# Splitting the late-phase FFN and projection matmuls on TensorE into two 64-column pieces

A Trainium2 kernel in raw Bass, reviewed for correctness before it was run.

## The reference

~~~python
import numpy as np
import jax
import jax.numpy as jnp
def _softmax(x, axis=-1):
    return jax.nn.softmax(x, axis=axis)
def _gelu(x):
    return jax.nn.gelu(x, approximate=True)
def _silu(x):
    return jax.nn.silu(x)
def _sigmoid(x):
    return jax.nn.sigmoid(x)
def _layernorm(x, axis=-1, eps=1e-05):
    m = jnp.mean(x, axis=axis, keepdims=True)
    v = jnp.var(x, axis=axis, keepdims=True)
    return (x - m) / jnp.sqrt(v + eps)
def _scatter_add(tgt, idx, src, axis=0):
    return tgt.at[idx].add(src)
def _segment_sum(src, seg, n):
    return jax.ops.segment_sum(src, seg, n)
kernel_name = 'mk_recurrent_d1_jaxref_r4_1ce301'
def setup_inputs(seed: int=0):
    np.random.seed(seed)
    _w = jnp.asarray
    def _L0_attn_setup():
        import jax, jax.numpy as jnp
        import numpy as np
        HEADS = 16
        BIAS_STRENGTH = 0.1
        LN_EPS = 1e-05
        def _layernorm(x, gamma, beta):
            mu = jnp.mean(x, axis=-1, keepdims=True)
            var = jnp.mean((x - mu) ** 2, axis=-1, keepdims=True)
            return (x - mu) * jax.lax.rsqrt(var + LN_EPS) * gamma + beta
        def _spatial_bias(spatial_centers, N, dtype):
            diff = spatial_centers[:, None, :] - spatial_centers[None, :, :]
            dist = jnp.sqrt(jnp.sum(diff * diff, axis=-1))
            max_dist = jnp.max(dist)
            core = jnp.where(max_dist > 1e-06, -dist / max_dist, 0.0) * BIAS_STRENGTH
            P = spatial_centers.shape[0]
            bias = jnp.zeros((N, N), dtype=dtype)
            return bias.at[1:P + 1, 1:P + 1].set(core.astype(dtype))
        key = jax.random.key(seed)
        ks = jax.random.split(key, 4)
        B, N, D, P = (2, 512, 256, 256)
        return {'x': jax.random.normal(ks[0], (B, N, D), dtype=jnp.float32), 'W_qkv': jax.random.normal(ks[1], (3 * D, D), dtype=jnp.float32) * D ** (-0.5), 'W_proj': jax.random.normal(ks[2], (D, D), dtype=jnp.float32) * D ** (-0.5), 'b_proj': jnp.zeros((D,), dtype=jnp.float32), 'ln_gamma': jnp.ones((D,), dtype=jnp.float32), 'ln_beta': jnp.zeros((D,), dtype=jnp.float32), 'spatial_centers': jax.random.uniform(ks[3], (P, 2), dtype=jnp.float32)}
    _L0_attn_in = _L0_attn_setup()
    def _L0_ffn_setup():
        import jax, jax.numpy as jnp
        import numpy as np
        DIM = 256
        DEPTH = 2
        HEADS = 8
        DIM_HEAD = 64
        WINDOW = 128
        INNER = HEADS * DIM_HEAD
        HID = int(DIM * 4 * 2 / 3)
        B, N = (2, 2048)
        QK_SCALE = 8.0
        def shift_token(t):
            t1, t2 = jnp.split(t, 2, axis=-1)
            t2 = jnp.pad(t2, ((0, 0), (1, 0), (0, 0)))[:, :-1]
            return jnp.concatenate([t1, t2], axis=-1)
        def l2norm(t):
            return t / jnp.clip(jnp.linalg.norm(t, axis=-1, keepdims=True), 1e-12)
        def rotate_half(x):
            x1, x2 = jnp.split(x, 2, axis=-1)
            return jnp.concatenate([-x2, x1], axis=-1)
        def rotary_xpos(q, k):
            n = q.shape[-2]
            half_idx = jnp.arange(0, DIM_HEAD, 2, dtype=jnp.float32)
            inv_freq = 1.0 / 10000.0 ** (half_idx / DIM_HEAD)
            t = jnp.arange(n, dtype=jnp.float32)
            freqs = t[:, None] * inv_freq[None, :]
            freqs = jnp.concatenate([freqs, freqs], axis=-1)
            base = (half_idx + 0.4 * DIM_HEAD) / (1.4 * DIM_HEAD)
            power = (t - n // 2) / float(WINDOW // 2)
            scale = base[None, :] ** power[:, None]
            scale = jnp.concatenate([scale, scale], axis=-1)
            cos, sin = (jnp.cos(freqs), jnp.sin(freqs))
            q = q * cos * scale + rotate_half(q) * sin * scale
            k = k * cos / scale + rotate_half(k) * sin / scale
            return (q, k)
        def local_attention(q, k, v):
            b, h, n, d = q.shape
            w = n // WINDOW
            bq = q.reshape(b, h, w, WINDOW, d) * QK_SCALE
            bk = k.reshape(b, h, w, WINDOW, d)
            bv = v.reshape(b, h, w, WINDOW, d)
            def look_around(t):
                p = jnp.pad(t, ((0, 0), (0, 0), (1, 0), (0, 0), (0, 0)))
                return jnp.concatenate([p[:, :, :w], p[:, :, 1:]], axis=3)
            bk, bv = (look_around(bk), look_around(bv))
            bt = jnp.arange(n).reshape(w, WINDOW)
            btp = jnp.pad(bt, ((1, 0), (0, 0)), constant_values=-1)
            btk = jnp.concatenate([btp[:w], btp[1:]], axis=1)
            sim = jnp.einsum('bhwid,bhwjd->bhwij', bq, bk)
            i = bt[:, :, None]
            j = btk[:, None, :]
            mask = (i < j) | (i > j + WINDOW) | (j == -1)
            sim = jnp.where(mask, -jnp.finfo(sim.dtype).max, sim)
            attn = jax.nn.softmax(sim, axis=-1)
            out = jnp.einsum('bhwij,bhwjd->bhwid', attn, bv)
            return out.reshape(b, h, n, d)
        def _layer(x, wqkv, qs, ksc, wo, lg, lb, w1, b1, w2, b2):
            b, n, _ = x.shape
            h = shift_token(x)
            qkv = h @ wqkv
            q, k, v = jnp.split(qkv, 3, axis=-1)
            to_heads = lambda t: t.reshape(b, n, HEADS, DIM_HEAD).transpose(0, 2, 1, 3)
            q, k, v = (to_heads(q), to_heads(k), to_heads(v))
            q = l2norm(q) * qs
            k = l2norm(k) * ksc
            q, k = rotary_xpos(q, k)
            o = local_attention(q, k, v)
            o = o.transpose(0, 2, 1, 3).reshape(b, n, INNER)
            x = x + o @ wo
            h = shift_token(x)
            mu = h.mean(-1, keepdims=True)
            var = h.var(-1, keepdims=True)
            h = (h - mu) / jnp.sqrt(var + 1e-05) * lg + lb
            h = h @ w1 + b1
            a, g = jnp.split(h, 2, axis=-1)
            h = a * jax.nn.gelu(g, approximate=False)
            x = x + h @ w2 + b2
            return x
        key = jax.random.key(seed)
        ks = jax.random.split(key, 6)
        return {'x': jax.random.normal(ks[0], (B, N, DIM), jnp.float32), 'wqkv': jax.random.normal(ks[1], (DEPTH, DIM, 3 * INNER), jnp.float32) * 0.02, 'q_scale': jnp.ones((DEPTH, DIM_HEAD), jnp.float32), 'k_scale': jnp.ones((DEPTH, DIM_HEAD), jnp.float32), 'wo': jax.random.normal(ks[2], (DEPTH, INNER, DIM), jnp.float32) * 0.02, 'ln_g': jnp.ones((DEPTH, DIM), jnp.float32), 'ln_b': jnp.zeros((DEPTH, DIM), jnp.float32), 'w1': jax.random.normal(ks[3], (DEPTH, DIM, 2 * HID), jnp.float32) * 0.02, 'b1': jnp.zeros((DEPTH, 2 * HID), jnp.float32), 'w2': jax.random.normal(ks[4], (DEPTH, HID, DIM), jnp.float32) * 0.02, 'b2': jnp.zeros((DEPTH, DIM), jnp.float32)}
    _L0_ffn_in = _L0_ffn_setup()
    _d = {'L0_attn_x': _L0_attn_in['x'], 'L0_attn_W_qkv': _L0_attn_in['W_qkv'], 'L0_attn_W_proj': _L0_attn_in['W_proj'], 'L0_attn_b_proj': _L0_attn_in['b_proj'], 'L0_attn_ln_gamma': _L0_attn_in['ln_gamma'], 'L0_attn_ln_beta': _L0_attn_in['ln_beta'], 'L0_attn_spatial_centers': _L0_attn_in['spatial_centers'], 'L0_ffn_wqkv': _L0_ffn_in['wqkv'], 'L0_ffn_q_scale': _L0_ffn_in['q_scale'], 'L0_ffn_k_scale': _L0_ffn_in['k_scale'], 'L0_ffn_wo': _L0_ffn_in['wo'], 'L0_ffn_ln_g': _L0_ffn_in['ln_g'], 'L0_ffn_ln_b': _L0_ffn_in['ln_b'], 'L0_ffn_w1': _L0_ffn_in['w1'], 'L0_ffn_b1': _L0_ffn_in['b1'], 'L0_ffn_w2': _L0_ffn_in['w2'], 'L0_ffn_b2': _L0_ffn_in['b2']}
    _x0 = _d['L0_attn_x']
    _d['L0_attn_x'] = jax.random.normal(jax.random.fold_in(jax.random.key(seed), 1), (2, 2048, 256), dtype=_x0.dtype)
    del _x0
    return _d
def reference(L0_attn_x, L0_attn_W_qkv, L0_attn_W_proj, L0_attn_b_proj, L0_attn_ln_gamma, L0_attn_ln_beta, L0_attn_spatial_centers, L0_ffn_wqkv, L0_ffn_q_scale, L0_ffn_k_scale, L0_ffn_wo, L0_ffn_ln_g, L0_ffn_ln_b, L0_ffn_w1, L0_ffn_b1, L0_ffn_w2, L0_ffn_b2):
    def _L0_attn_ref(x, W_qkv, W_proj, b_proj, ln_gamma, ln_beta, spatial_centers):
        import jax, jax.numpy as jnp
        import numpy as np
        HEADS = 16
        BIAS_STRENGTH = 0.1
        LN_EPS = 1e-05
        def _layernorm(x, gamma, beta):
            mu = jnp.mean(x, axis=-1, keepdims=True)
            var = jnp.mean((x - mu) ** 2, axis=-1, keepdims=True)
            return (x - mu) * jax.lax.rsqrt(var + LN_EPS) * gamma + beta
        def _spatial_bias(spatial_centers, N, dtype):
            diff = spatial_centers[:, None, :] - spatial_centers[None, :, :]
            dist = jnp.sqrt(jnp.sum(diff * diff, axis=-1))
            max_dist = jnp.max(dist)
            core = jnp.where(max_dist > 1e-06, -dist / max_dist, 0.0) * BIAS_STRENGTH
            P = spatial_centers.shape[0]
            bias = jnp.zeros((N, N), dtype=dtype)
            return bias.at[1:P + 1, 1:P + 1].set(core.astype(dtype))
        B, N, D = x.shape
        H = HEADS
        hd = D // H
        scale = hd ** (-0.5)
        qkv = jnp.einsum('bnd,ed->bne', x, W_qkv)
        qkv = qkv.reshape(B, N, 3, H, hd).transpose(2, 0, 3, 1, 4)
        q, k, v = (qkv[0], qkv[1], qkv[2])
        attn = jnp.einsum('bhnd,bhmd->bhnm', q, k) * scale
        P = spatial_centers.shape[0]
        if N >= P + 1:
            attn = attn + _spatial_bias(spatial_centers, N, x.dtype)[None, None]
        attn = jax.nn.softmax(attn, axis=-1)
        out = jnp.einsum('bhnm,bhmd->bhnd', attn, v)
        out = out.transpose(0, 2, 1, 3).reshape(B, N, D)
        out = jnp.einsum('bnd,ed->bne', out, W_proj) + b_proj
        return out + _layernorm(x, ln_gamma, ln_beta)
    def _L0_ffn_ref(x, wqkv, q_scale, k_scale, wo, ln_g, ln_b, w1, b1, w2, b2):
        import jax, jax.numpy as jnp
        import numpy as np
        DIM = 256
        DEPTH = 2
        HEADS = 8
        DIM_HEAD = 64
        WINDOW = 128
        INNER = HEADS * DIM_HEAD
        HID = int(DIM * 4 * 2 / 3)
        B, N = (2, 2048)
        QK_SCALE = 8.0
        def shift_token(t):
            t1, t2 = jnp.split(t, 2, axis=-1)
            t2 = jnp.pad(t2, ((0, 0), (1, 0), (0, 0)))[:, :-1]
            return jnp.concatenate([t1, t2], axis=-1)
        def l2norm(t):
            return t / jnp.clip(jnp.linalg.norm(t, axis=-1, keepdims=True), 1e-12)
        def rotate_half(x):
            x1, x2 = jnp.split(x, 2, axis=-1)
            return jnp.concatenate([-x2, x1], axis=-1)
        def rotary_xpos(q, k):
            n = q.shape[-2]
            half_idx = jnp.arange(0, DIM_HEAD, 2, dtype=jnp.float32)
            inv_freq = 1.0 / 10000.0 ** (half_idx / DIM_HEAD)
            t = jnp.arange(n, dtype=jnp.float32)
            freqs = t[:, None] * inv_freq[None, :]
            freqs = jnp.concatenate([freqs, freqs], axis=-1)
            base = (half_idx + 0.4 * DIM_HEAD) / (1.4 * DIM_HEAD)
            power = (t - n // 2) / float(WINDOW // 2)
            scale = base[None, :] ** power[:, None]
            scale = jnp.concatenate([scale, scale], axis=-1)
            cos, sin = (jnp.cos(freqs), jnp.sin(freqs))
            q = q * cos * scale + rotate_half(q) * sin * scale
            k = k * cos / scale + rotate_half(k) * sin / scale
            return (q, k)
        def local_attention(q, k, v):
            b, h, n, d = q.shape
            w = n // WINDOW
            bq = q.reshape(b, h, w, WINDOW, d) * QK_SCALE
            bk = k.reshape(b, h, w, WINDOW, d)
            bv = v.reshape(b, h, w, WINDOW, d)
            def look_around(t):
                p = jnp.pad(t, ((0, 0), (0, 0), (1, 0), (0, 0), (0, 0)))
                return jnp.concatenate([p[:, :, :w], p[:, :, 1:]], axis=3)
            bk, bv = (look_around(bk), look_around(bv))
            bt = jnp.arange(n).reshape(w, WINDOW)
            btp = jnp.pad(bt, ((1, 0), (0, 0)), constant_values=-1)
            btk = jnp.concatenate([btp[:w], btp[1:]], axis=1)
            sim = jnp.einsum('bhwid,bhwjd->bhwij', bq, bk)
            i = bt[:, :, None]
            j = btk[:, None, :]
            mask = (i < j) | (i > j + WINDOW) | (j == -1)
            sim = jnp.where(mask, -jnp.finfo(sim.dtype).max, sim)
            attn = jax.nn.softmax(sim, axis=-1)
            out = jnp.einsum('bhwij,bhwjd->bhwid', attn, bv)
            return out.reshape(b, h, n, d)
        def _layer(x, wqkv, qs, ksc, wo, lg, lb, w1, b1, w2, b2):
            b, n, _ = x.shape
            h = shift_token(x)
            qkv = h @ wqkv
            q, k, v = jnp.split(qkv, 3, axis=-1)
            to_heads = lambda t: t.reshape(b, n, HEADS, DIM_HEAD).transpose(0, 2, 1, 3)
            q, k, v = (to_heads(q), to_heads(k), to_heads(v))
            q = l2norm(q) * qs
            k = l2norm(k) * ksc
            q, k = rotary_xpos(q, k)
            o = local_attention(q, k, v)
            o = o.transpose(0, 2, 1, 3).reshape(b, n, INNER)
            x = x + o @ wo
            h = shift_token(x)
            mu = h.mean(-1, keepdims=True)
            var = h.var(-1, keepdims=True)
            h = (h - mu) / jnp.sqrt(var + 1e-05) * lg + lb
            h = h @ w1 + b1
            a, g = jnp.split(h, 2, axis=-1)
            h = a * jax.nn.gelu(g, approximate=False)
            x = x + h @ w2 + b2
            return x
        for l in range(DEPTH):
            x = _layer(x, wqkv[l], q_scale[l], k_scale[l], wo[l], ln_g[l], ln_b[l], w1[l], b1[l], w2[l], b2[l])
        return x
    x = L0_attn_x
    xn = _layernorm(x, axis=-1)
    s = _L0_attn_ref(xn, L0_attn_W_qkv, L0_attn_W_proj, L0_attn_b_proj, L0_attn_ln_gamma, L0_attn_ln_beta, L0_attn_spatial_centers)
    g = _silu(_L0_ffn_ref(xn, L0_ffn_wqkv, L0_ffn_q_scale, L0_ffn_k_scale, L0_ffn_wo, L0_ffn_ln_g, L0_ffn_ln_b, L0_ffn_w1, L0_ffn_b1, L0_ffn_w2, L0_ffn_b2))
    x = x + s * g
    return x
_drawn_inputs = setup_inputs
def setup_inputs(seed=0):
    import zlib
    import numpy as np
    out = dict(_drawn_inputs(seed))
    spreads = {'L0_attn_b_proj': (0.0, 0.1),
     'L0_attn_ln_gamma': (1.0, 0.2),
     'L0_attn_ln_beta': (0.0, 0.1),
     'L0_ffn_q_scale': (1.0, 0.6),
     'L0_ffn_k_scale': (1.0, 0.6),
     'L0_ffn_ln_g': (1.0, 0.6),
     'L0_ffn_ln_b': (0.0, 0.8),
     'L0_ffn_b1': (0.0, 0.8),
     'L0_ffn_b2': (0.0, 0.1)}
    factors = {'L0_attn_spatial_centers': 8.0,
     'L0_ffn_wqkv': 4.309,
     'L0_ffn_wo': 4.217,
     'L0_ffn_w1': 2.759,
     'L0_ffn_w2': 2.755}
    for name, (base, spread) in spreads.items():
        noise = np.random.default_rng([zlib.crc32(name.encode()), seed]).standard_normal(out[name].shape)
        drawn = base * np.exp(spread * noise) if base else spread * noise
        out[name] = jnp.asarray(drawn.astype(out[name].dtype))
    for name, factor in factors.items():
        out[name] = (out[name] * factor).astype(out[name].dtype)
    return out
~~~

## The kernel before

This version passed the check below.

Parts that the change does not touch are left out, as marked.

~~~python
from contextlib import ExitStack
import numpy as np
import concourse.bass as bass
from concourse import mybir
P = 128
F32 = mybir.dt.float32
BF16 = mybir.dt.bfloat16
ALU = mybir.AluOpType
ACT = mybir.ActivationFunctionType
AX = mybir.AxisListType
RMAX = bass.bass_isa.ReduceOp.max
BANK = 512
B, N, D = 2, 2048, 256
T = B * N
HEADS, HD = 16, 16
SCALE = float(HD) ** -0.5
PTS = 256
LN_EPS = 1e-5
CHUNK = 512
NCHUNK = T // CHUNK
JT = CHUNK // P
NMB = 2 * D // P
QC = N // CHUNK
KB = N // P
STEPS = B * QC * KB
GROUPS = B * QC
PARTS = 3
TERM_ROWS = 6 * HD
SHIFT_ROWS = 2
CT = 32
AUG = TERM_ROWS + SHIFT_ROWS
LEAD = KB + 10
MSTEP = 13
PRING = 16
SRING = 3
ST_USES = STEPS + GROUPS
PAIRS = STEPS // 2
PV_USES = KB // 4 * 2
PVH = GROUPS * PV_USES
VW = 32
LAYERS = 2
WINDOW = 128
NWIN = N // WINDOW
LH, LD = 8, 64
INNER = LH * LD
PAIR = P // LD
NPAIR = LH // PAIR
HID = int(D * 4 * 2 / 3)
HB = 6
FULL = HID // P
REST = HID - FULL * P
SHARED = 2 * FULL
SHARED_ROWS = 64 + REST
PLAIN_SPOT = ((2, 0), (2, 1), (3, 0), (3, 1), (3, 2))
U_WAITS = {0: 2, 2: 3, 3: 4, 4: 6}
HIDDEN_COLS = SHARED * P + SHARED_ROWS
QK_SCALE = 8.0
NORM_MIN = 1e-12
MASKED = 1e25
ITEMS = LAYERS * B
DIST_MIN = 1e-6
BIAS_STRENGTH = 0.1
PV_PLAN = {10: (0, 0, 0), 12: (0, 0, 1), 14: (0, 4, 0), 0: (-1, 4, 1),
           2: (-1, 8, 0), 4: (-1, 8, 1), 6: (-1, 12, 0), 7: (-1, 12, 1)}
HALF = CHUNK // 2
SUMS_STEP = 7
FIRST_STEP = 9
def build(nc, x, wqkT, wvT, wpT, b_proj, gamma, beta, centers, centersT, wqkv, qk_gain, qk_gain_swapped, rotary,
          wo, ln_gain, ln_bias, w1, b1, w2, b2, out):
    xT_dram = nc.dram_tensor("xT_scratch", (2, P, T), F32, kind="Internal").ap()
    q_dram = nc.dram_tensor("q_parts", (HEADS, HD, PARTS, T), BF16, kind="Internal").ap()
    k_dram = nc.dram_tensor("k_parts", (HEADS, HD, PARTS, T), BF16, kind="Internal").ap()
    res_dram = nc.dram_tensor("res_scratch", (T, D), F32, kind="Internal").ap()
    acc_dram = nc.dram_tensor("acc_scratch", (B, HEADS, P, N), F32, kind="Internal").ap()
    with ExitStack() as top:
        def sem(name):
            return top.enter_context(nc.semaphore(name))
        banks = top.enter_context(nc.psum_tensor("banks", [P, 8, BANK], F32))
        def keep(name, shape, dt):
            return top.enter_context(nc.sbuf_tensor(name, shape, dt))
        ident = keep("ident", [P, P], F32)
        identb = keep("identb", [P, P], BF16)
        wqkv_sb = keep("wqkv_sb", [P, LAYERS, 2, 3 * INNER], F32)
        w1_sb = keep("w1_sb", [P, LAYERS, 2, HIDDEN_COLS], F32)
        w2_sb = keep("w2_sb", [P, LAYERS, HB, D], F32)
        wp_sb = keep("wp_sb", [P, 2, D], F32)
        b1_sb = keep("b1_sb", [P, LAYERS, SHARED + 1], F32)
        b2_sb = keep("b2_sb", [P, LAYERS, 2], F32)
        lng_sb = keep("lng_sb", [P, LAYERS, 2], F32)
        lnb_sb = keep("lnb_sb", [P, LAYERS, 2], F32)
        gains = keep("gains", [P, LAYERS, 4, LD], F32)
        early = ExitStack()
        def sb(name, shape, dt):
            return early.enter_context(nc.sbuf_tensor(name, shape, dt))
# ... lines 95 to 113 left out
        def pb(name, shape, dt):
            return phase1.enter_context(nc.sbuf_tensor(name, shape, dt))
# ... lines 116 to 134 left out
        def fb(name, shape, dt=F32):
            return late.enter_context(nc.sbuf_tensor(name, shape, dt))
# ... lines 137 to 141 left out
        half_power = fb("half_power", [P, LH])
        xT = fb("xT", [P, LAYERS, B, 2, 1 + WINDOW])
        x1T = fb("x1T", [P, LAYERS, B, 2, 1 + WINDOW])
        kT = fb("kT", [P, LAYERS, B, NPAIR, 2 * WINDOW])
        vw = fb("vw", [P, LAYERS, B, 2, INNER])
        qT = fb("qT", [P, B, NPAIR, WINDOW])
        norms = fb("norms", [P, B, 2 * LH])
        masked = fb("masked", [P, B, LH, 2 * WINDOW])
# ... lines 150 to 152 left out
        flat_masked = masked[:].rearrange("p b h t -> p b (h t)")
        squares = flat_masked[:, :, 0:2 * INNER].rearrange("p b (s e) -> p b s e", s=2)
        crossed = flat_masked[:, :, 2 * INNER:4 * INNER].rearrange("p b (s e) -> p b s e", s=2)
        flat_pT = pT[:].rearrange("p b h c t -> p b (h c t)")
        turned = flat_pT[:, :, 0:2 * INNER].rearrange("p b (s e) -> p b s e", s=2)
        gated = flat_pT[:, :, 0:HB * WINDOW].rearrange("p b (j t) -> p b j t", t=WINDOW)
        uT = flat_pT[:, :, HB * WINDOW:2 * HB * WINDOW].rearrange("p b (j t) -> p b j t", t=WINDOW)
        oT = fb("oT", [P, B, NPAIR, WINDOW])
        fstats = fb("fstats", [P, B, 6])
        fmv = fb("fmv", [P, B, 2])
        hn = fb("hn", [P, B, D])
        hnT = fb("hnT", [P, B, 2, WINDOW])
        yT = fb("yT", [P, B, 2, WINDOW])
        heads_win = fb("heads_win", [P, B, 2, 2, 4, WINDOW])
        heads_T = fb("heads_T", [P, B, 2, WINDOW])
        x_win = fb("x_win", [P, B, D])
        res_win = fb("res_win", [P, B, D])
        silu = fb("silu", [P, B, D])
        s_win = fb("s_win", [P, B, D])
        y_tok = fb("y_tok", [P, B, D])
        wo_sb = fb("wo_sb", [P, LAYERS, NPAIR, D])
        late.close()
        consts_in = sem("consts_in")
# ... lines 176 to 295 left out
        def at(i, k, n=1, per=1):
            return i * (ITEMS * per) + (k * per + n)
        def parts_of(k):
            return (k // B) % LAYERS, k % B
        def lanes(b):
            return 4 * b
        def place(hh):
            return hh // 4 * 4 + hh % 2 * 2 + hh // 2 % 2
        def head_at(p):
            return p // 4 * 4 + p % 2 * 2 + p // 2 % 2
        def places(n):
            first = 0 if n == 0 else LH // 2
            return range(first, first + LH // 2)
        def is_final(k):
            return k % ITEMS >= ITEMS - B
        def final_of(i, k):
            return i * B + k % B
        def items(engine):
            yield 0, 0, True
# ... lines 315 to 325 left out
        def ring(h, use):
            return (h * ST_USES + use) % SRING
        def use_of(step):
            return step + (step + KB - MSTEP - 1) // KB
        def turns():
            yield 0, range(FIRST_STEP), False
# ... lines 332 to 335 left out
        NCONST = 4
        AUG_LOADS = 16 * 12
        LN_STEPS = 6
        FF_WEIGHTS = 16 * 12
        @block.sync
        def _(sp):
# ... lines 342 to 364 left out
            def load_aug(h, b):
                for dram, aug, first, single in ((q_dram, q_aug, 0, 0), (k_dram, k_aug, 1, 2)):
                    src = dram[bass.ds(h, 1), :, :, b * N:(b + 1) * N][0].rearrange("d s t -> s d t")
                    for row, part, n in ((0, first, 2), (2, single, 1), (3, 0, 3)):
                        for s_ in range(n):
                            sp.dma_start(aug[(row + s_) * HD:(row + s_ + 1) * HD, b, :], src[part + s_]
                                         ).then_inc(aug_loaded[b], 16)
            for c, it, u, ahead, ahead2 in chunks(nc.sync):
                if ahead2:
                    after_next = nc.sync.snap((c + 4) % NCHUNK)
                    token = nc.sync.snap(c * CHUNK)
                else:
                    token = c * CHUNK
                rows = [(q_dram if mb < 2 else k_dram)[mb % 2 * (P // HD):(mb % 2 + 1) * (P // HD), :, :,
                                                       bass.ds(token, CHUNK)].rearrange("h d s t -> (h d) s t")
                        for mb in range(NMB)]
# ... lines 381 to 409 left out
            def load_weights(group):
                if group == 0:
                    sp.dma_start(wqkv_sb[:], wqkv.rearrange("l (k p) e -> p l k e", p=P)).then_inc(ff_weights, 16)
                elif group == 2:
                    sp.dma_start(w1_sb[:], w1.rearrange("l (k p) e -> p l k e", p=P)).then_inc(ff_weights, 16)
                elif group == 4:
                    sp.dma_start(w2_sb[:], w2.rearrange("l (j p) e -> p l j e", p=P)).then_inc(ff_weights, 16)
                    sp.dma_start(wp_sb[:], wpT.rearrange("(k p) e -> p k e", p=P)).then_inc(ff_weights, 16)
                elif group == 5:
                    sp.dma_start(b1_sb[:], b1).then_inc(ff_weights, 16)
# ... lines 420 to 432 left out
            def load_window(w, b):
                sp.dma_start(xT[:, 0, b, :, 1:], xT_dram[:, :, bass.ds(w * WINDOW + b * N, WINDOW)]
                             .rearrange("k p t -> p k t")).then_inc(x_window[b], 16)
            def heads():
# ... lines 437 to 459 left out
            sp.wait_ge(phase2_end, 4)
            sp.dma_start(wo_sb[:], wo.rearrange("l (k p) e -> p l k e", p=P)).then_inc(wo_in, 16)
            for b in range(B):
                nc.sync.sem_inc(result_stored[b], 16)
# ... lines 464 to 506 left out
        def _(pool):
# ... lines 508 to 572 left out
            pool.wait_ge(bias_done, HEADS * 6)
            nc.gpsimd.memset(xT[:, 1], 0.0).then_inc(ff_const, 1)
            nc.gpsimd.memset(xT[:, 0, :, :, 0:1], 0.0).then_inc(ff_const, 1)
            nc.gpsimd.memset(x1T[:], 0.0).then_inc(ff_const, 1)
            nc.gpsimd.memset(half_power[:], -0.5).then_inc(ff_const, 1)
# ... lines 578 to 600 left out
            def move(dst, src):
# ... lines 602 to 605 left out
                return nc.gpsimd.tensor_tensor(dst, src, ones.to_broadcast(shape), ALU.mult)
            def invert_norms(i, k, sums, first, last):
                b = k % B
                norm = norms[:, b, first:last]
                pool.wait_ge(norm_sums, at(i, k, sums, 4))
                nc.gpsimd.tensor_tensor(norm, norm, half_power[:, 0:last - first], ALU.pow).then_inc(inv_norms, 1)
            def invert_k(i, k):
                invert_norms(i, k, 2, LH, 2 * LH)
# ... lines 614 to 637 left out
            def carry_inputs(i, k):
                l, b = parts_of(k)
                pool.wait_ge(x1_ready, at(i, k))
                move(xT[:, l, b, :, 0:1], xT[:, l, b, :, WINDOW:]).then_inc(x_carried, 1)
            def carry_values(i, k):
                l, b = parts_of(k)
# ... lines 644 to 706 left out
        def _(act):
# ... lines 708 to 714 left out
            def first_part(c, mb):
                act.wait_ge(parts_stored[mb], c * 16 + 16)
                act.wait_ge(qk_done, c * NMB + (mb + 1))
                nc.scalar.copy(parts[:, mb, 0 if mb < 2 else 2], banks[:, 2 + mb, :]).then_inc(part1, 1)
            def second_part(c, mb):
                act.wait_ge(rest_ready, (c + 1) * NMB + (mb + 1))
# ... lines 721 to 745 left out
            act.wait_ge(phase1_end, 1)
            def save_shift(group, bank):
                b, qc = (group // QC) % B, group % QC
                nc.scalar.copy(q_aug[TERM_ROWS:AUG, b, qc * CHUNK:(qc + 1) * CHUNK],
                               banks[TERM_ROWS:AUG, bank, 0:CHUNK // 2].bitcast(BF16)).then_inc(shift_saved, 1)
            def save_sums(h, group):
                act.wait_ge(pv_done, h * PVH + ((group + 1) * PV_USES + 1))
# ... lines 753 to 760 left out
            for h, steps, ends in turns():
                for step in steps:
                    group, kb, use = step // KB, step % KB, use_of(step)
                    if ends and step >= STEPS:
                        if step == STEPS + SUMS_STEP:
                            save_sums(h, group - 1)
                        continue
                    act.wait_ge(st_ready, h * ST_USES + (use + 2 - (ends and step > STEPS - KB + MSTEP)))
                    act.wait_ge(pv_done, h * PVH + (1 if step < PRING else (step - PRING) // 4 * 2 + 3))
                    nc.scalar.activation(probs[:, step % PRING, :], banks[:, ring(h, use), :], ACT.Exp,
                                         scale=SCALE).then_inc(prob_ready, 1)
# ... lines 772 to 824 left out
            def keep_spread(i, k):
                b = k % B
                act.wait_ge(spread_done, at(i, k))
                nc.scalar.copy(oT[:, b], banks[:, lanes(b) + 2, :]).then_inc(spread_kept, 1)
            def keep_normed(i, k):
                l, b = parts_of(k)
# ... lines 831 to 837 left out
            def gelu(i, k):
                l, b = parts_of(k)
                for j in range(HB):
                    if j % 4 == 0:
                        act.wait_ge(w1_done, at(i, k, j // 2 + 1, 4))
                    rows, column = (slice(0, P), FULL + j) if j < FULL else (slice(64, SHARED_ROWS), SHARED)
                    last = nc.scalar.activation(gated[0:rows.stop - rows.start, b, j],
                                                banks[rows, lanes(b) + j // 4, (j % 4) * P:(j % 4 + 1) * P],
# ... lines 846 to 859 left out
            for i, k, more in items(nc.scalar):
# ... lines 861 to 865 left out
                keep_spread(i, k)
                if k > 0 and is_final(k - 1):
                    keep_branch(i, k - 1)
                if more:
# ... lines 870 to 879 left out
        def _(dve):
# ... lines 881 to 916 left out
            def split_rest(c, mb):
                dve.wait_ge(part1, c * NMB + (mb + 1))
                nc.vector.tensor_tensor(rest[:, mb], banks[:, 2 + mb, :], parts[:, mb, 0 if mb < 2 else 2],
                                        ALU.subtract).then_inc(rest_ready, 1)
            nc.vector.sem_inc(rest_ready, NMB)
# ... lines 922 to 959 left out
            def max_pair(h, t):
                group, q, half = t // (PAIRS // GROUPS), (t // 2) % QC, t % 2
                if t % (PAIRS // GROUPS) == 0 and h * GROUPS + group >= 2:
                    dve.wait_ge(max_step, 2 * (h * GROUPS + group - 2) + 1)
                dve.wait_ge(smax_ready, h * PAIRS + (t + 1))
# ... lines 965 to 991 left out
            for h, steps, ends in turns():
                for step in steps:
                    tile = step + LEAD
                    if ends and tile >= STEPS:
                        continue
                    if tile % 2 == 1:
# ... lines 998 to 1006 left out
            def cross(i, k, n, crossed_done):
# ... lines 1008 to 1010 left out
                if n == 1:
                    dve.wait_ge(squares_done, at(i, k, 1, 2))
                else:
                    dve.wait_ge(qk_ready, at(i, k, 2, 2))
                qk = banks[:, lanes(b) + n, :].rearrange("p (h d) -> p h d", d=LD)
# ... lines 1016 to 1025 left out
            def turn_q(i, k):
                b = k % B
                dve.wait_ge(q_crossed, at(i, k))
                for n in range(2):
                    cols = slice(n * INNER // 2, (n + 1) * INNER // 2)
                    nc.vector.tensor_tensor(turned[:, b, 0, cols], turned[:, b, 0, cols], crossed[:, b, 0, cols],
                                            ALU.add).then_inc(q_turned, 1)
            def turn_k(i, k):
# ... lines 1034 to 1042 left out
            def bound_norms(i, k, n):
                b = k % B
                norm = norms[:, b, n * LH:(n + 1) * LH]
                dve.wait_ge(norm_sums, at(i, k, 3 - 2 * n, 4))
                nc.vector.tensor_scalar(norm, norm, NORM_MIN * NORM_MIN, 1.0 if n else QK_SCALE ** -2, ALU.max,
                                        ALU.mult).then_inc(norm_sums, 1)
            def largest(i, k, n):
# ... lines 1050 to 1072 left out
            def scale_o(i, k):
                b = k % B
                dve.wait_ge(spread_kept, at(i, k))
                dve.wait_ge(o_done, at(i, k))
                nc.vector.tensor_tensor(oT[:, b], banks[:, lanes(b), :].rearrange("p (j t) -> p j t", t=WINDOW),
                                        oT[:, b], ALU.mult).then_inc(o_kept, 1)
            def add_attention(i, k):
                l, b = parts_of(k)
                dve.wait_ge(wo_done, at(i, k))
                dve.wait_ge(x1_carried, at(i, k))
                nc.vector.tensor_tensor(x1T[:, l, b, :, 1:], banks[:, lanes(b) + 1, 0:D]
                                        .rearrange("p (f t) -> p f t", t=WINDOW), xT[:, l, b, :, 1:],
                                        ALU.add).then_inc(x1_ready, 1)
            def normalise(i, k):
# ... lines 1087 to 1098 left out
            def gate(i, k, part):
# ... lines 1100 to 1102 left out
                for j in range(2 * part, 2 * part + 2):
                    rows, column, (bank, place_) = (P, j, PLAIN_SPOT[j]) if j < FULL else (REST, SHARED, (1, 1))
                    nc.vector.scalar_tensor_tensor(
                        uT[0:rows, b, j], banks[0:rows, lanes(b) + bank, place_ * P:(place_ + 1) * P],
                        b1_sb[0:rows, l, column:column + 1], gated[0:rows, b, j], ALU.add, ALU.mult
                        ).then_inc(u_ready, 1)
            def add_hidden(i, k):
                l, b = parts_of(k)
                dve.wait_ge(w2_done, at(i, k))
                if l < LAYERS - 1:
                    dve.wait_ge(x_carried, at(i, k + B))
                    dst = xT[:, l + 1, b, :, 1:]
                else:
                    dst = yT[:, b]
                for f in range(2):
# ... lines 1118 to 1126 left out
            def scale_heads(i, k):
                b = k % B
                dve.wait_ge(heads_inv, final_of(i, k) + 1)
                dve.wait_ge(proj_done, final_of(i, k) + 1)
                nc.vector.tensor_tensor(heads_T[:, b], heads_win[:, b, 0, :, 0, :], heads_win[:, b, 1, :, 0, :],
                                        ALU.mult).then_inc(heads_ready, 1)
            def add_first(i, k):
# ... lines 1134 to 1180 left out
        def _(pe):
# ... lines 1182 to 1226 left out
            def bank_free(h, use):
                if h * ST_USES + use < SRING:
                    return
                if use < SRING:
                    h, use = h - 1, use + ST_USES
                group, kb = divmod(use - SRING, KB + 1)
                if kb == MSTEP + 1:
                    pe.wait_ge(shift_saved, h * GROUPS + (group + 2))
                else:
                    pe.wait_ge(prob_ready, h * STEPS + (group * KB + kb - (kb > MSTEP) + 2))
            def shift_rows(h, group, use):
                pe.wait_ge(shift_ready, h * GROUPS + (group + 1))
                bank_free(h, use)
                if h == 0 and group == 0:
                    pe.wait_ge(identb_set, 1)
                for j in range(JT):
# ... lines 1243 to 1246 left out
            def scores_to_exp(h, step):
# ... lines 1248 to 1256 left out
                last.then_inc(st_ready, 1)
            def weighted(h, group, first, half):
                b = group // QC
                if first == 0 and half == 0:
                    pe.wait_ge(acc_saved, h * GROUPS + (group + 1))
                    pe.wait_ge(v_copied, h * 2 + (3 + b))
                    if group % QC == 0:
                        pe.wait_ge(bias_done, h * 6 + (b * 3 + 3))
                if half == 0:
                    pe.wait_ge(prob_ready, h * STEPS + (group * KB + first + 5))
                cols = slice(half * HALF, (half + 1) * HALF)
                for g in range(4):
                    last = nc.tensor.matmul(banks[CT * g:CT * g + VW, 3, cols], v_cur[:, b, first + g, :],
                                            probs[:, (group * KB + first + g) % PRING, cols],
                                            start=(first == 0 and half == 0), stop=(first == KB - 4),
                                            skip_group_check=True)
                last.then_inc(pv_done, 1)
            nc.tensor.sem_inc(pv_done, 1)
            pe.wait_ge(aug_loaded[0], AUG_LOADS)
            for t in range(KB):
                max_tile(0, t)
            shift_rows(0, 0, 0)
            for t in range(KB, LEAD):
                max_tile(0, t)
            pe.wait_ge(minus_set, 1)
            for h, steps, ends in turns():
                for step in steps:
                    group, kb = step // KB, step % KB
                    if not (ends and step >= STEPS):
                        scores_to_exp(h, step)
                    ago, first, half = PV_PLAN.get(kb, (-2 * GROUPS, 0, 0))
                    if group + ago >= 0:
                        weighted(h, group + ago, first, half)
                    pair = (step + LEAD) // 2
                    if step % 2 == 1 and not (ends and pair >= PAIRS):
                        if pair == PAIRS // 2:
                            pe.wait_ge(aug_loaded[1], h * AUG_LOADS + AUG_LOADS)
                        if pair == PAIRS:
                            pe.wait_ge(aug_loaded[0], h * AUG_LOADS + 2 * AUG_LOADS)
                        for t in (2 * pair, 2 * pair + 1):
                            max_tile(h * PAIRS, t)
                    if kb == MSTEP and not (ends and group + 1 >= GROUPS):
                        shift_rows(h, group + 1, use_of(step) + 1)
            pe.wait_ge(pv_done, HEADS * PVH + 1)
            nc.tensor.sem_inc(phase2_end, 1)
            pe.wait_ge(prob_ready, HEADS * STEPS + 1)
            pe.wait_ge(acc_saved, HEADS * GROUPS + 1)
            pe.wait_ge(smax_read, HEADS * PAIRS + 2)
            pe.wait_ge(ff_const, 10)
            pe.wait_ge(ff_weights, FF_WEIGHTS)
            def project(i, k, n):
                l, b = parts_of(k)
                if n == 1:
                    if l == 0:
                        pe.wait_ge(x_window[b], i * 16 + (16 * (k // ITEMS) + 16))
                    pe.wait_ge(x2_ready, at(i, k))
                for f in range(2):
                    last = nc.tensor.matmul(banks[:, lanes(b) + n, :], xT[:, l, b, f, 1 - f:1 - f + WINDOW],
                                            wqkv_sb[:, l, f, n * INNER:(n + 1) * INNER],
                                            start=(f == 0), stop=(f == 1))
                last.then_inc(qk_ready, 1)
            def project_v(i, k):
                l, b = parts_of(k)
                if l == 0:
                    pe.wait_ge(y_kept, final_of(i, k) + (B * (k // ITEMS) + 1))
                for f in range(2):
                    last = nc.tensor.matmul(banks[:, lanes(b) + 2, :], xT[:, l, b, f, 1 - f:1 - f + WINDOW],
                                            wqkv_sb[:, l, f, 2 * INNER:], start=(f == 0), stop=(f == 1))
                last.then_inc(v_ready, 1)
            def transpose_q(i, k):
                l, b = parts_of(k)
                if l == 0:
                    pe.wait_ge(sum_ready, final_of(i, k) + (B * (k // ITEMS) + 1))
                for j in range(NPAIR):
                    if j % 2 == 0:
                        pe.wait_ge(q_turned, at(i, k, j // 2 + 1, 2))
                    last = nc.tensor.transpose(banks[:, lanes(b) + 3, j * P:(j + 1) * P],
                                               turned[:, b, 0, j * P:(j + 1) * P], ident[:])
                last.then_inc(qT_done, 1)
            def transpose_k(i, k):
                b = k % B
                pe.wait_ge(k_turned, at(i, k))
                for j in range(NPAIR):
                    last = nc.tensor.transpose(banks[:, lanes(b) + 1, j * P:(j + 1) * P],
                                               turned[:, b, 1, j * P:(j + 1) * P], ident[:])
                last.then_inc(kT_done, 1)
            def scores(i, k, n):
                l, b = parts_of(k)
                if k == 0 and n == 0:
                    pe.wait_ge(k_zeroed, 1)
                if n == 0:
                    pe.wait_ge(kT_kept, at(i, k))
                    pe.wait_ge(qT_kept, at(i, k))
                    pe.wait_ge(squares_done, at(i, k, 2, 2))
                else:
                    pe.wait_ge(v_kept, at(i, k))
                for j in range(NPAIR // 2):
                    for r in range(PAIR):
                        p = places(n)[j + r * (NPAIR // 2)]
                        rows = slice(r * LD, (r + 1) * LD)
                        col = (p % 2) * 2 * WINDOW
                        last = nc.tensor.matmul(banks[:, lanes(b) + p // 2, col:col + 2 * WINDOW],
                                                qT[rows, b, head_at(p) // 2, :], kT[rows, l, b, head_at(p) // 2, :],
                                                start=True, stop=True)
                last.then_inc(scores_done, 1)
            def transpose_probs(i, k, n):
                b = k % B
                first = places(n)[0]
                pe.wait_ge(exp_done, at(i, k, n + 1, 2))
                nc.tensor.sem_inc(exp_seen, 1)
                for p in places(n):
                    for c in range(2):
                        col = ((p - first) * 2 + c) * LD
                        for r in range(2):
                            rows = slice(r * LD, (r + 1) * LD)
                            last = nc.tensor.transpose(banks[:, lanes(b) + first // 2 + r, col:col + LD],
                                                       masked[rows, b, p, c * P:(c + 1) * P], ident[rows, rows])
                last.then_inc(pT_done, 1)
            def spread_sums(i, k):
                b = k % B
                pe.wait_ge(widened, at(i, k))
                pe.wait_ge(pT_kept, at(i, k, 2, 2))
                for j in range(NPAIR):
                    last = nc.tensor.transpose(banks[:, lanes(b) + 2, j * P:(j + 1) * P],
                                               oT[:, b, j, :], ident[:])
                last.then_inc(spread_done, 1)
            def weighted_values(i, k):
                l, b = parts_of(k)
                if k == 0:
                    pe.wait_ge(v_zeroed, 1)
                for j in range(NPAIR):
                    for c in range(2):
                        for r in range(PAIR):
                            hh = j * PAIR + r
                            last = nc.tensor.matmul(banks[r * LD:(r + 1) * LD, lanes(b), j * P:(j + 1) * P],
                                                    vw[:, l, b, c, hh * LD:(hh + 1) * LD], pT[:, b, place(hh), c, :],
                                                    start=(c == 0), stop=(c == 1))
                last.then_inc(o_done, 1)
            def project_o(i, k):
                l, b = parts_of(k)
                if k == 0:
                    pe.wait_ge(wo_in, 16)
                pe.wait_ge(o_kept, at(i, k))
                for f in range(2):
                    for j in range(NPAIR):
                        last = nc.tensor.matmul(banks[:, lanes(b) + 1, f * P:(f + 1) * P],
                                                wo_sb[:, l, j, f * P:(f + 1) * P], oT[:, b, j, :],
                                                start=(j == 0), stop=(j == NPAIR - 1))
                last.then_inc(wo_done, 1)
            def transpose_h(i, k):
                l, b = parts_of(k)
                pe.wait_ge(x1_ready, at(i, k))
                for f in range(2):
                    last = nc.tensor.transpose(banks[:, lanes(b) + 3, f * P:(f + 1) * P],
                                               x1T[:, l, b, f, 1 - f:1 - f + WINDOW], ident[:])
                last.then_inc(h_done, 1)
            def transpose_normed(i, k):
                b = k % B
                pe.wait_ge(hn_ready, at(i, k))
                nc.tensor.sem_inc(hn_seen, 1)
                for f in range(2):
                    for r in range(2):
                        rows = slice(r * LD, (r + 1) * LD)
                        last = nc.tensor.transpose(banks[:, lanes(b) + 1 + 2 * r, D + f * LD:D + (f + 1) * LD],
                                                   hn[rows, b, f * P:(f + 1) * P], ident[rows, rows])
                last.then_inc(hnT_done, 1)
            def hidden(i, k, chunks):
                l, b = parts_of(k)
                pe.wait_ge(hnT_kept, at(i, k))
                for c in chunks:
                    bank, place_ = PLAIN_SPOT[c] if c < FULL else ((c - FULL) // 4, (c - FULL) % 4)
                    width = P if c < SHARED else SHARED_ROWS
                    for f in range(2):
                        last = nc.tensor.matmul(
                            banks[0:width, lanes(b) + bank, place_ * P:(place_ + 1) * P],
                            w1_sb[:, l, f, c * P:c * P + width], hnT[:, b, f, :], start=(f == 0), stop=(f == 1))
                last.then_inc(w1_done, 1)
            def project_hidden(i, k):
                l, b = parts_of(k)
                pe.wait_ge(gelu_done, at(i, k, 2, 3))
                for j in range(HB):
                    if j in U_WAITS:
                        pe.wait_ge(u_ready, at(i, k, U_WAITS[j], HB))
                    for f in range(2):
                        last = nc.tensor.matmul(banks[:, lanes(b), f * P:(f + 1) * P],
                                                w2_sb[:, l, j, f * P:(f + 1) * P], uT[:, b, j, :],
                                                start=(j == 0 and f == 0), stop=(j == HB - 1 and f == 1))
                last.then_inc(w2_done, 1)
            def project_heads(i, k):
                b = k % B
                pe.wait_ge(heads_ready, final_of(i, k) + 1)
                for f in range(2):
                    last = nc.tensor.matmul(banks[:, lanes(b) + 3, 0:D], heads_T[:, b, f, :], wp_sb[:, f, :],
                                            start=(f == 0), stop=(f == 1))
                last.then_inc(proj_done, 1)
            def transpose_y(i, k):
                b = k % B
                pe.wait_ge(x2_ready, at(i, k + B))
                for f in range(2):
                    last = nc.tensor.transpose(banks[:, lanes(b) + 2, f * P:(f + 1) * P], yT[:, b, f, :], ident[:])
                last.then_inc(y_done, 1)
            nc.tensor.sem_inc(proj_done, B)
            for n in (1, 0):
                project(0, 0, n)
            transpose_k(0, 0)
            transpose_q(0, 0)
            project_v(0, 0)
            for n in range(2):
                scores(0, 0, n)
            for i, k, more in items(nc.tensor):
                for n in range(2):
                    transpose_probs(i, k, n)
                if more:
                    project(i, k + 1, 1)
                spread_sums(i, k)
                weighted_values(i, k)
                if more:
                    project(i, k + 1, 0)
                project_o(i, k)
                if more:
                    transpose_k(i, k + 1)
                    transpose_q(i, k + 1)
                transpose_h(i, k)
                if more:
                    project_v(i, k + 1)
                    scores(i, k + 1, 0)
                transpose_normed(i, k)
                if more:
                    scores(i, k + 1, 1)
                hidden(i, k, range(FULL, FULL + 4))
                hidden(i, k, range(2))
                hidden(i, k, range(FULL + 4, SHARED + 1))
                hidden(i, k, range(2, FULL))
                project_hidden(i, k)
                if is_final(k):
                    project_heads(i, k)
                    transpose_y(i, k)
_INS = {
    "x": lambda i: i["L0_attn_x"],
# ... lines 1496 to 1511 left out
    "b1": lambda i: hidden_rows(i["L0_ffn_b1"]),
    "w2": lambda i: np.pad(i["L0_ffn_w2"], ((0, 0), (0, HB * P - HID), (0, 0))),
    "b2": lambda i: by_block(i["L0_ffn_b2"], 2, P),
}
def rotary_tables():
# ... lines 1517 to 1526 left out
    tabs[:, 2:] *= np.float32(-1)
    return np.ascontiguousarray(tabs.reshape(NWIN, WINDOW, 4, LD), dtype=np.float32)
def swapped(a):
    return np.concatenate([a[..., LD // 2:], a[..., :LD // 2]], axis=-1)
def by_block(a, blocks, size):
    return a.reshape(a.shape[0], blocks, size).transpose(2, 0, 1)
def hidden_columns(a):
    plain, gates = a[..., :HID], a[..., HID:]
    gap = np.zeros(a.shape[:-1] + (64 - REST,), dtype=a.dtype)
    return np.concatenate([plain[..., :FULL * P], gates[..., :FULL * P], plain[..., FULL * P:], gap,
                           gates[..., FULL * P:]], axis=-1)
def hidden_rows(a):
    columns = hidden_columns(a)
    padded = np.pad(columns, ((0, 0), (0, (SHARED + 1) * P - HIDDEN_COLS)))
    return by_block(padded, SHARED + 1, P)
def kernel(**inputs):
    import numpy as _np
# ... lines 1544 to 1548 left out
    for name, lay in _INS.items():
        a = _np.ascontiguousarray(lay(inputs))
        arrays[f"in_{name}"] = a
        args.append(nc.dram_tensor(f"in_{name}", a.shape, _mybir.dt.from_np(a.dtype), kind="ExternalInput").ap())
    out = nc.dram_tensor("out_0", (B, N, D), F32, kind="ExternalOutput").ap()
    build(nc, *args, out)
    r = _run(nc, [arrays], core_ids=[0])
    return r.results[0]["out_0"]
~~~

## The change

Most projections of the windowed FFN phase load 128 stationary columns in one matmul. The change adds `in_halves`, which cuts the stationary operand into 64-column pieces. Each piece is issued as its own matmul into the matching 64 output partitions, so that the two pieces occupy separate column tiles of the array and one piece's weight load can overlap the other's streaming. It is applied to the q and v projections, the attention output, both FFN matmuls and the heads projection, while the k projection (`n == 1`) stays whole. Results, semaphores and bank layout are meant to stay as they were.

~~~diff
--- before.py
+++ after.py
@@ -41,8 +41,9 @@
 LAYERS = 2
 WINDOW = 128
 NWIN = N // WINDOW
 LH, LD = 8, 64
+COLS = 64
 INNER = LH * LD
 PAIR = P // LD
 NPAIR = LH // PAIR
 HID = int(D * 4 * 2 / 3)
@@ -1303,26 +1304,36 @@
             pe.wait_ge(acc_saved, HEADS * GROUPS + 1)
             pe.wait_ge(smax_read, HEADS * PAIRS + 2)
             pe.wait_ge(ff_const, 10)
             pe.wait_ge(ff_weights, FF_WEIGHTS)
+            def in_halves(out, stationary, moving, start, stop):
+                cols = stationary.shape[-1]
+                for first in range(0, cols, COLS):
+                    size = min(COLS, cols - first)
+                    last = nc.tensor.matmul(out[first:first + size], stationary[:, first:first + size], moving,
+                                            start=start, stop=stop)
+                return last
             def project(i, k, n):
                 l, b = parts_of(k)
                 if n == 1:
                     if l == 0:
                         pe.wait_ge(x_window[b], i * 16 + (16 * (k // ITEMS) + 16))
                     pe.wait_ge(x2_ready, at(i, k))
                 for f in range(2):
-                    last = nc.tensor.matmul(banks[:, lanes(b) + n, :], xT[:, l, b, f, 1 - f:1 - f + WINDOW],
-                                            wqkv_sb[:, l, f, n * INNER:(n + 1) * INNER],
-                                            start=(f == 0), stop=(f == 1))
+                    out, tokens = banks[:, lanes(b) + n, :], xT[:, l, b, f, 1 - f:1 - f + WINDOW]
+                    weights = wqkv_sb[:, l, f, n * INNER:(n + 1) * INNER]
+                    if n == 1:
+                        last = nc.tensor.matmul(out, tokens, weights, start=(f == 0), stop=(f == 1))
+                    else:
+                        last = in_halves(out, tokens, weights, start=(f == 0), stop=(f == 1))
                 last.then_inc(qk_ready, 1)
             def project_v(i, k):
                 l, b = parts_of(k)
                 if l == 0:
                     pe.wait_ge(y_kept, final_of(i, k) + (B * (k // ITEMS) + 1))
                 for f in range(2):
-                    last = nc.tensor.matmul(banks[:, lanes(b) + 2, :], xT[:, l, b, f, 1 - f:1 - f + WINDOW],
-                                            wqkv_sb[:, l, f, 2 * INNER:], start=(f == 0), stop=(f == 1))
+                    last = in_halves(banks[:, lanes(b) + 2, :], xT[:, l, b, f, 1 - f:1 - f + WINDOW],
+                                     wqkv_sb[:, l, f, 2 * INNER:], start=(f == 0), stop=(f == 1))
                 last.then_inc(v_ready, 1)
             def transpose_q(i, k):
                 l, b = parts_of(k)
                 if l == 0:
@@ -1398,11 +1409,11 @@
                     pe.wait_ge(wo_in, 16)
                 pe.wait_ge(o_kept, at(i, k))
                 for f in range(2):
                     for j in range(NPAIR):
-                        last = nc.tensor.matmul(banks[:, lanes(b) + 1, f * P:(f + 1) * P],
-                                                wo_sb[:, l, j, f * P:(f + 1) * P], oT[:, b, j, :],
-                                                start=(j == 0), stop=(j == NPAIR - 1))
+                        last = in_halves(banks[:, lanes(b) + 1, f * P:(f + 1) * P],
+                                         wo_sb[:, l, j, f * P:(f + 1) * P], oT[:, b, j, :],
+                                         start=(j == 0), stop=(j == NPAIR - 1))
                 last.then_inc(wo_done, 1)
             def transpose_h(i, k):
                 l, b = parts_of(k)
                 pe.wait_ge(x1_ready, at(i, k))
@@ -1426,29 +1437,29 @@
                 for c in chunks:
                     bank, place_ = PLAIN_SPOT[c] if c < FULL else ((c - FULL) // 4, (c - FULL) % 4)
                     width = P if c < SHARED else SHARED_ROWS
                     for f in range(2):
-                        last = nc.tensor.matmul(
-                            banks[0:width, lanes(b) + bank, place_ * P:(place_ + 1) * P],
-                            w1_sb[:, l, f, c * P:c * P + width], hnT[:, b, f, :], start=(f == 0), stop=(f == 1))
+                        last = in_halves(banks[0:width, lanes(b) + bank, place_ * P:(place_ + 1) * P],
+                                         w1_sb[:, l, f, c * P:c * P + width], hnT[:, b, f, :],
+                                         start=(f == 0), stop=(f == 1))
                 last.then_inc(w1_done, 1)
             def project_hidden(i, k):
                 l, b = parts_of(k)
                 pe.wait_ge(gelu_done, at(i, k, 2, 3))
                 for j in range(HB):
                     if j in U_WAITS:
                         pe.wait_ge(u_ready, at(i, k, U_WAITS[j], HB))
                     for f in range(2):
-                        last = nc.tensor.matmul(banks[:, lanes(b), f * P:(f + 1) * P],
-                                                w2_sb[:, l, j, f * P:(f + 1) * P], uT[:, b, j, :],
-                                                start=(j == 0 and f == 0), stop=(j == HB - 1 and f == 1))
+                        last = in_halves(banks[:, lanes(b), f * P:(f + 1) * P],
+                                         w2_sb[:, l, j, f * P:(f + 1) * P], uT[:, b, j, :],
+                                         start=(j == 0 and f == 0), stop=(j == HB - 1 and f == 1))
                 last.then_inc(w2_done, 1)
             def project_heads(i, k):
                 b = k % B
                 pe.wait_ge(heads_ready, final_of(i, k) + 1)
                 for f in range(2):
-                    last = nc.tensor.matmul(banks[:, lanes(b) + 3, 0:D], heads_T[:, b, f, :], wp_sb[:, f, :],
-                                            start=(f == 0), stop=(f == 1))
+                    last = in_halves(banks[:, lanes(b) + 3, 0:D], heads_T[:, b, f, :], wp_sb[:, f, :],
+                                     start=(f == 0), stop=(f == 1))
                 last.then_inc(proj_done, 1)
             def transpose_y(i, k):
                 b = k % B
                 pe.wait_ge(x2_ready, at(i, k + B))
~~~

## The check

The check is the build for the chip, then a run in the instruction-level simulator with its race detector on. The run must end, and the outputs must be finite and agree with the reference within bounds. The ways it can end:

A. it passes
B. a data race: two accesses to the same memory (SBUF, PSUM or DRAM) that nothing orders, a PSUM bank conflict among them
C. a semaphore race: a wait that different increments can meet, or an increment or clear that is not ordered with a wait and can change what the wait sees
D. deadlock or hang: instructions wait on each other for ever, whether the build finds the cycle, the simulator stops, or the run times out
E. NaN or inf turns up in an output or on the way
F. wrong values: finite, but they differ from the reference by more than the check allows
G. a read of memory that was never written or still holds another tile's data, or an access out of bounds
H. the build refuses the kernel: no space, an operand or instruction that the hardware rules do not allow, or a check of the builder such as low-precision accumulation
I. the chip stops the program with an error

## The review, before the run

**Accumulation flags, the highest risk.** `in_halves` passes the same `start` and `stop` to both pieces. The Trainium skill's PSUM page says a starting matmul clears written-bits over its whole bank, but only on the 32-partition quadrants it writes. Piece 0 covers quadrants 0 and 1, and piece 1 covers quadrants 2 and 3. Neither piece can clear the other's bits.

`project_hidden` is the delicate user. It starts only at `j == 0 and f == 0`, and `f == 1` relies on cleared bits to overwrite columns 128 to 255.
- At j=0, f=0 both pieces start, so all four quadrants of bank `lanes(b)` are clear.
- At j=0, f=1 both pieces overwrite. Every later j adds.
- Only j=5, f=1 stops, once per piece.

In `project_o`, each f runs its four j to the end before the next start. In `hidden`, each chunk closes both pieces at f=1 before the next chunk starts in that bank.

**Group check of the builder.** **Group check.** Two groups are now open at once in one bank, on partitions 0–63 and 64–127. `weighted_values` already does this: c=0 starts r=0 and r=1, then c=1 stops both, with no `skip_group_check`. It passed, so interleaved groups on separate halves are accepted. `project_hidden` also passed before without that flag while using one start for two column ranges.

**Legality of the tiles.** `weighted_values` is a precedent for fp32, K=128, M=64 with output at partition 0 or 64. N=512 was already used by `project`. For the shared chunk, HID=682 gives FULL=5, REST=42 and SHARED_ROWS=106. The pieces are 64 and 42 columns, with output rows 0–63 and 64–105. Starting at 64, 42 columns fit a 64-column tile. The gates read by `gelu` at `slice(64, SHARED_ROWS)` come exactly from piece 1. The plain rows 0–41 read by the gate come from piece 0.

**Indices.** `out[first:first + size]` and `stationary[:, first:first + size]` use the same offset, so stationary column m still lands on output partition m. Each `out` is a 2-D access pattern with partitions first. `moving` is unchanged, so the contraction and its order are unchanged.

**Semaphore counts.** `in_halves` returns the last piece and each caller still increments once. Per item that is `qk_ready` 2, `v_ready` 1, `wo_done` 1, `w1_done` 4 and `w2_done` 1, plus `proj_done` 1 per final item. No wait changed. The increment covers piece 0 because matmuls complete in program order, as the skill's TensorE page states. `weighted` and `weighted_values` already signal once after several column tiles.

**PSUM conflicts.** The pieces write the same banks as before, in different quadrants. Row-tiled work on the same bank is separated by waits:
- `transpose_normed` (banks 1 and 3) comes before `hidden`, which waits on `hnT_kept`.
- `scores` n=0 (banks 0 and 1) waits on `kT_kept`, `qT_kept` and `squares_done` after `project` n=0.
- `scores` n=1 (banks 2 and 3) waits on `v_kept` after `project_v`.

Items k and k+1 use different groups of four banks. Bank reuse across items still goes through `x2_ready`, waited on in `project` n=1, which precedes n=0 in PE order, and after a final item also through `y_kept` for bank 2 and `sum_ready` for bank 3. `project_hidden` still waits on `gelu_done` and `u_ready` before overwriting bank 0.

**SBUF reuse.** `xT`, `oT`, `hnT`, `uT` and `heads_T` are read by the same functions, between the same waits and the same final increment.

**Unwritten reads.** The pieces together cover all of each old output. Rows 106–127 of the shared chunk were unwritten before too, and the visible readers do not touch them.

**Deadlock and numerics.** No wait was added or moved. Every element gets the same products in the same order.

**Least trust.** The 42-column piece at partition 64 in `hidden` has no exact precedent in the file. The single-start group in `project_hidden` comes next. Both hold under the quadrant rule.

A 92%, B 2%, C 1%, D 1%, E 0.5%, F 1.5%, G 0.5%, H 1%, I 0.5%

Forecast: A.

## The result

The version passed the check. It also gave the right result on a Trainium2 chip.

## Which parts matter

Each of these was run through the same check:

- the change without its part at lines 1314 to 1324 (from `last = nc.tensor.matmul(banks[:, lanes(b) + n, :], xT[:, l, b, f, 1 - `) of the kernel before: passed the check
- the change without its part at lines 1402 to 1404 (from `last = nc.tensor.matmul(banks[:, lanes(b) + 1, f * P:(f + 1) * P],`) of the kernel before: passed the check
- the change without its part at lines 1441 to 1450 (from `last = nc.tensor.matmul(banks[:, lanes(b), f * P:(f + 1) * P],`) of the kernel before: passed the check

## Why

The version passed, and every place that looked risky is closed by a line, by a documented rule or by a precedent in the same file.

**Accumulation bits.** `in_halves` gives both pieces the same `start` and `stop`. The Trainium skill's page "PSUM — Partial Sum Buffer" says that a starting matmul clears written-bits over its bank, but only in the 32-partition quadrants it writes. Piece 0 covers quadrants 0 and 1, and piece 1 covers quadrants 2 and 3, so neither disturbs the other.

`project_hidden` needs the most care, because it starts once for two column ranges. Its bank `lanes(b)` was filled earlier by `hidden` for c = 5 to 8, places 0 to 3. Each of those chunks starts anew and clears the bits of the whole bank, so by that rule only columns 384 to 511 still have bits set.
- At j = 0, f = 0 both pieces start and clear all four quadrants.
- At j = 0, f = 1 neither starts, and columns 128 to 255 are overwritten because their bits are clear.
- The other five j add.

Had the helper passed `start` only where `first == 0`, the second pieces of `hidden` would have left bits set over columns 0 to 511 in quadrants 2 and 3, and nothing would have cleared them before `project_hidden`. On a chip, output partitions 64–127 would then have added onto old gate values, giving wrong numbers.

**Groups open together.** In `weighted_values`, c = 0 starts r = 0 and r = 1 in the same columns of one bank, on partitions 0–63 and 64–127, and c = 1 stops both, without `skip_group_check`. That passed before the change, and the new pieces interleave in the same way.

**Output offset.** `out[first:first + size]` and `stationary[:, first:first + size]` share one offset, so stationary column m still lands on partition m. Leaving the offset off `out` would have put both pieces on partitions 0–63.

**The shared chunk.** HID is 682, so REST is 42 and SHARED_ROWS is 106. The pieces are 64 and 42 columns wide, at partitions 0 and 64. `gelu` reads `slice(64, SHARED_ROWS)`, which is exactly piece 1. The gate reads rows 0 to 41, inside piece 0. With COLS = 48 the second piece would have started at partition 48, which is not one of the column tile starts 0/32/64/96.

**Completion.** Each function still increments once, on the last piece: `last.then_inc(w2_done, 1)` and its like. Matmuls end in issue order, so that increment also covers piece 0. `weighted_values` already signalled r = 0 through r = 1. Returning the first piece instead would have let readers start before the last piece had landed.

**Other accesses to the banks.** Each piece contracts all 128 rows, so the pieces differ only in column tile and partitions. The total footprint, the waits in front of it and the semaphore behind it are as before. The row-tiled `transpose_normed` stays apart from `hidden` by `pe.wait_ge(hnT_kept, at(i, k))`.

**What the runs add.** Three runs each took one part out: `project` with `project_v`, then `project_o`, then `project_hidden` with `project_heads`. All passed, so none of these parts was covering for a fault in the rest. `hidden` was split in every one of them, and no run shows it whole beside split neighbours.

**What is not settled.** No timing is shown, so whether the pieces overlap or save time is open. How finely the check tracks groups is known only through the precedent and the runs that passed. The slips above were not run.

## On a chip

The chip run gave the right result, so the simulator's view of the quadrant rule was not contradicted there. The Trainium skill's page "PSUM — Partial Sum Buffer" says that different column tiles may access one bank at the same time on disjoint partitions, which is how the code places its pieces. A single right result says nothing about speed, and nothing shown measures it.

## The review in hindsight

The forecast was right. The deciding step was working out the flags by quadrant: "Piece 0 covers quadrants 0 and 1, and piece 1 covers quadrants 2 and 3. Neither piece can clear the other's bits." It was then applied to `project_hidden`, the one user that starts only once for two column ranges.

The second useful step was taking `weighted_values` as a precedent that had already passed, for tile legality, for groups open together and for one increment after several column tiles.

The review named the 42-column piece as least trusted. The runs with a part left out do not touch `hidden`, but that piece is in every version with the change that passed. The review does not work out which bits `hidden` leaves set in bank `lanes(b)`. By the quadrant rule its last start there, for c = 8, leaves them set only over columns 384 to 511, which `project_hidden` does not write.

## What to carry to other kernels

When a matmul is split along its stationary columns, check that every piece that writes its own quadrants gets its own starting flag, because the clear reaches only the quadrants written. Check that output and stationary slices share one offset, that each piece starts at partition 0, 32, 64 or 96, and that the increment sits on the last piece issued. A function in the same kernel that already interleaves pieces in this way, and has passed, is strong evidence for what the check accepts.
